# A change to a kernel

A Trainium2 kernel in raw Bass. Each change is traced through the code before it is run; then its result is given, and at the end why.

## The inputs

The reference program's inputs, by name, type and shape:

~~~text
L0_attn_a_x: float32 [4, 1024, 128]
L0_attn_a_W_kv_down: float32 [128, 128]
L0_attn_a_W_k_up: float32 [128, 128]
L0_attn_a_W_v_up: float32 [128, 128]
L0_attn_a_W_q: float32 [128, 128]
L0_attn_a_W_q_rope: float32 [128, 32]
L0_attn_a_W_k_rope: float32 [128, 32]
L0_attn_a_W_o: float32 [128, 128]
L0_attn_b_Wq: float32 [128, 128]
L0_attn_b_Wk: float32 [128, 128]
L0_attn_b_Wv: float32 [128, 128]
L0_ffn_router_w: float32 [8, 128]
L0_ffn_w1: float32 [8, 128, 512]
L0_ffn_b1: float32 [8, 512]
L0_ffn_w2: float32 [8, 512, 128]
L0_ffn_b2: float32 [8, 128]
~~~

## The kernel

This version passes the check below. Parts that the changes do not touch are left out, as marked.

~~~python
from contextlib import ExitStack
import concourse.bass as bass
from concourse import mybir
F32 = mybir.dt.float32
BF16 = mybir.dt.bfloat16
F32R = mybir.dt.float32r
I32, U32 = mybir.dt.int32, mybir.dt.uint32
ALU = mybir.AluOpType
ACT = mybir.ActivationFunctionType
AX = mybir.AxisListType
P = 128
B, T, D = 4, 1024, 128
NC = T // P
HALF = 512
# ... lines 15 to 21 left out
NE, HID = 8, 512
KH = HID // P
# ... lines 24 to 27 left out
R = 2 * NE
# ... lines 29 to 31 left out
PRIME = 2
# ... lines 33 to 36 left out
def mk_program(nc, x_in, w_kv_down, w_k_up, w_v_up, w_q, w_q_rope, w_k_rope, w_o, wq_b, wk_b, wv_b,
               router_w, w1, b1, w2, b2, cos2, sin2, out):
    ctx = ExitStack()
    with ctx:
# ... lines 41 to 54 left out
        def prime(e):
            for made in over:
                e.sem_clear(made)
            for made in fresh:
                e.sem_inc(made, PRIME)
# ... lines 60 to 65 left out
        def passed(e):
            e.sem_inc(s_passed, 1)
        x_sb = sb("x_sb", [P, B * NC, D])
        ident = sb("ident", [P, P])
# ... lines 70 to 79 left out
        b1t = sb("b1t", [P, NE * KH])
# ... lines 81 to 89 left out
        in_block = sb("in_block", [P, 4])
# ... lines 91 to 95 left out
                "found": sb("found_kept", [P, 1], I32), "last_tok": sb("last_tok_kept", [R, 1], U32)}
# ... lines 97 to 105 left out
        bank = [pb(f"bank{i}") for i in range(4)]
        wide = [pb(f"wide{i}_2") for i in range(2)]
# ... lines 108 to 112 left out
        def load():
# ... lines 114 to 116 left out
            with nc.Block() as block:
# ... lines 118 to 172 left out
                def _(e):
# ... lines 174 to 178 left out
                    e.transpose(bank[1][:, 64:64 + NE], rwn[:, :], ident[0:NE, 0:NE]).then_inc(s_t, 1)
                @block.vector
                def _(e):
# ... lines 182 to 192 left out
                    e.tensor_scalar(row_diff[:, :], row_diff[:, :], R - 1, None, ALU.bitwise_and).then_inc(s_i, 1)
# ... lines 194 to 202 left out
                    e.tensor_scalar(of_chunk[:, 2:3], of_chunk[:, 2:3], float(P // R), None, ALU.mult).then_inc(s_i, 1)
# ... lines 204 to 216 left out
        class Norm:
# ... lines 218 to 262 left out
            def scalar_evac(self, e, b, par, free, count):
                e.wait_ge(free, PRIME + count)
                for h in range(NHALF):
                    e.wait_ge(self.tr, PRIME + b * NHALF + h + 1)
                    e.activation(self.xnT_buf[par][:, h * HALF:(h + 1) * HALF], bank[h][:, :],
                                 ACT.Copy).then_inc(self.ev, 1)
        def project(latent, ahead_of):
            buf, give_back = of_phase()
            ln = Norm(buf)
            two = range(2)
# ... lines 273 to 280 left out
            s_v, s_vev, s_out = sem("v"), sem("v_ev"), [sem(f"parts_out{i}") for i in two]
# ... lines 282 to 286 left out
            with nc.Block() as block:
# ... lines 288 to 328 left out
                def _(e):
                    ln.scalar_std(e)
                    ln.scalar_evac(e, 0, 0, s_v, 0)
                    def body(b, par, ahead):
                        if latent:
                            e.wait_ge(s_v, PRIME + (b * NHALF - NHALF if not (isinstance(b, int) and b == 0) else 0))
                            for h in range(NHALF):
                                e.wait_ge(s_c, PRIME + b * NHALF + h + 1)
                                e.activation(cT[par][:, h * HALF:(h + 1) * HALF], wide[0][:, h * HALF:(h + 1) * HALF],
                                             ACT.Copy).then_inc(s_cev, 1)
                        e.wait_ge(s_out[par], PRIME + (b // 2) * 16 * dma_per_b)
                        for t in range(2):
                            if t and ahead:
                                ln.scalar_evac(e, b + 1, 1 - par, s_v, b * NHALF)
                            for h in range(NHALF):
                                n = t * NHALF + h
                                e.wait_ge(s_mm, PRIME + b * NQ + n + 1)
                                e.activation(parts[par][:, t, 0, h * HALF:(h + 1) * HALF], bank[2 + n % 2][:, :],
                                             ACT.Copy).then_inc(s_hi, 1)
                            for h in range(NHALF if not latent else 0):
                                n = t * NHALF + h
                                e.wait_ge(s_r1, PRIME + b * NQ + n + 1)
                                e.activation(parts[par][:, t, 1, h * HALF:(h + 1) * HALF], resid[:, n, :],
                                             ACT.Copy).then_inc(s_mid, 1)
                        for h in range(NHALF):
                            cols = slice(h * HALF, (h + 1) * HALF)
                            if latent:
                                e.wait_ge(s_rr, PRIME + b * NHALF + h + 1)
                                e.activation(rparts[par][:, 0, cols], rot[h][:, 0, :], ACT.Copy).then_inc(s_rhi, 1)
# ... lines 358 to 366 left out
                def _(e):
                    ln.vector_stats(e)
                    ln.vector(e, 0, 0)
                    def body(b, par, ahead):
                        if ahead:
                            ln.vector(e, b + 1, 1 - par)
                        for n in range(NQ):
                            t, h = divmod(n, NHALF)
                            e.wait_ge(s_hi, PRIME + b * NQ + n + 1)
                            if latent:
                                cols = slice(h * HALF, (h + 1) * HALF)
                                e.tensor_tensor(parts[par][:, t, 1, cols], bank[2 + n % 2][:, :],
                                                parts[par][:, t, 0, cols].bitcast(F32), ALU.subtract).then_inc(s_r1, 1)
                            else:
                                e.wait_ge(s_lo, PRIME + ((b - 1) * NQ + n + 1 if not (isinstance(b, int) and b == 0) else 0))
                                e.tensor_tensor(resid[:, n, :], bank[2 + n % 2][:, :],
                                                parts[par][:, t, 0, h * HALF:(h + 1) * HALF], ALU.subtract).then_inc(s_r1, 1)
                        if latent:
                            for h in range(NHALF):
                                e.wait_ge(s_rp, PRIME + (b * NHALF + h + 1) * 4)
                                cols = slice(h * HALF, (h + 1) * HALF)
                                e.tensor_tensor(rot[h][:, 1, :], wide[1][0:2 * DR, cols], cs[0:2 * DR, cols], ALU.mult)
                                e.tensor_tensor(rot[h][:, 2, :], wide[1][2 * DR:P, cols], cs[2 * DR:P, cols],
# ... lines 390 to 408 left out
                def _(e):
# ... lines 410 to 430 left out
                    for par in two:
                        e.wait_ge(s_out[par], PRIME + B // 2 * 16 * dma_per_b)
            give_back()
        class CausalStacks:
# ... lines 435 to 451 left out
            def load(self, e, s):
# ... lines 453 to 456 left out
                for J in range(NHALF):
                    cols = slice(J * HALF, (J + 1) * HALF)
                    for n, (of_q, of_k) in enumerate(RPAIRS):
                        for dst, t, part in ((self.q[at][:, J], 0, of_q), (self.k[at][:, :, cols], 1, of_k)):
# ... lines 461 to 463 left out
                            if self.is_new(s):
                                src = rope_dram[part, b, t * DR:(t + 1) * DR, cols].rearrange("r (o x) -> r o x", o=1)
                                e.dma_start(dst[n * DR:(n + 1) * DR, :, :].bitcast(F32),
                                            src.broadcast_to([DR, GH, HALF])).then_inc(self.s_in[at][J], 16)
        def attend_causal(stacks, results):
# ... lines 469 to 471 left out
            NP = FIRST + SECOND
# ... lines 473 to 493 left out
            stage = [buf(f"stage{i}", [P, NC, D]) for i in range(2)]
            stT = [buf(f"stT{i}", [P, HALF]) for i in range(2)]
            lent = bank[2][:, :]
# ... lines 497 to 500 left out
            s_rows, s_lent = sem("rows_out"), sem("bank_lent", False)
            LENT = {8: (13, 15, 17, 19, 21, 23), 9: (13, 15, 17, 19, 21, 23), 10: (13, 15, 17, 19, 21, 23), 11: (13, 15, 19, 21, 23),
                    12: (13, 15, 17, 19, 21, 23), 13: (13, 15, 17, 19, 21, 23), 14: (13, 15, 19), 15: (13, 15, 17, 19)}
            step_at = [NP * s + at for s, ats in LENT.items() for at in ats]
            last_of = {NP * s + ats[-1] for s, ats in LENT.items()}
            steps_of = lambda part: in_turn(part(joins[0]), part(joins[1]), part(routed), part(joins[2]))
            staged_at = {8 * NP + 5: 0, 8 * NP + 9: 1, 13 * NP + 5: 2}
            assert len(step_at) == 3 * JoinProjected.STEPS + routed.STEPS
# ... lines 509 to 525 left out
            def spare_of(w):
                G, j, sides = score_at(w)
                return next((side * HALF + HALF - P for side, (_, _, width, _) in enumerate(sides) if width < HALF), None)
# ... lines 529 to 541 left out
            with nc.Block() as block:
                @block.tensor
                def _(e):
                    def t_score(u):
                        s, J, kc, j, q0 = unit(u)
                        at = s % NBUF
                        e.matmul(bank[u % 2][:, q0:HALF], k_st[at][0:KROW, j, kc * P:(kc + 1) * P],
                                 q_st[at][0:KROW, J, j, q0:HALF], start=True, stop=True).then_inc(s_st, 1)
                    def score(w, side):
                        G, j, sides = score_at(w)
                        c, kh, width, diag = sides[side]
                        at, col = G // 2 % NBUF, side * HALF
                        if diag:
                            e.matmul(wide[w % 2][:, col + width - P:col + width], identb[:, :], mask_qk[:, :],
                                     start=True, stop=False, skip_group_check=True)
                        return e.matmul(wide[w % 2][:, col:col + width], q_st[at][0:KS, G % 2, j, c * P:(c + 1) * P],
                                        k_st[at][0:KS, j, kh * HALF:kh * HALF + width], start=not diag, stop=True,
                                        skip_group_check=True)
                    def turn_max(w):
                        G, col = turns[w]
                        return e.transpose(wide[w % 2][0:2 * GH * CPH, col:col + P], mx2[G % 2][:, :, :].rearrange("p i m -> p (i m)"),
                                           ident[:, :])
                    def weigh(quad, half):
                        for i in range(GH):
# ... lines 566 to 568 left out
                            qs = slice(mid, HALF) if half else slice(q0, mid)
                            ins = e.matmul(bank[2 + J][32 * j:32 * (j + 1), qs], vst[s % 2][:, kc, j, :], pT[:, u % NPB, qs],
                                           start=(kc == 0 and half == 0), stop=(kc == (J + 1) * CPH - 1 and half == 1),
                                           tile_position=(0, 32 * j), skip_group_check=True)
                            if half:
                                ins.then_inc(s_pv, 1)
                    steps = steps_of(lambda part: part.tensor(e))
                    for t in range(-LEAD, LAST + 10):
                        w, u = t + LEAD, 2 * t
                        tiles, scores = 0 <= t < LAST, w < LAST
                        if t - 2 in step_at:
                            e.wait_ge(s_y, PRIME + 2 * ((t - 2) // NP) + 1)
                            next(steps)
# ... lines 582 to 610 left out
                        if 0 <= t - 3 < LAST and t % 2:
# ... lines 612 to 616 left out
                            if t - 3 == begins(half_of(t - 3)) and half_of(t - 3) >= 2:
                                e.wait_ge(s_y, PRIME + half_of(t - 3) - 1)
                                if half_of(t - 3) % 2 == 0 and half_of(t - 3) // 2 - 1 in LENT:
                                    e.wait_ge(s_lent, half_of(t - 3) // 2 - 8)
# ... lines 621 to 624 left out
                        if t - 3 in ends:
                            H = ends[t - 3]
                            e.wait_ge(s_oev, PRIME + H + 1)
                            for c in range(CPH):
                                ins = e.transpose(bank[2 + H % 2][:, c * P:(c + 1) * P], o_sb[:, c * P:(c + 1) * P], ident[:, :])
                            ins.then_inc(s_ot, 1)
                @block.vector
                def _(e):
                    def keep_max(w):
                        G, col = turns[w]
                        if G >= 2:
                            e.wait_ge(s_row[G % 2], G // 2 * 16)
# ... lines 637 to 642 stand in the diff
                            e.wait_ge(s_s, w + 1)
                            if w == begins(G) and G >= 2:
                                e.wait_ge(s_m2, PRIME + G - 1)
                            at = j * CPH + c
                            if c == d:
                                ins = e.tensor_reduce(mx[G % 2][:, at:at + 1], wide[w % 2][:, 0:HALF + right], AX.X, ALU.max)
                            else:
                                e.tensor_reduce(mx[G % 2][:, at:at + 1], wide[w % 2][:, 0:left], AX.X, ALU.max)
                                ins = e.tensor_reduce(mx[G % 2][:, at + 1:at + 2], wide[w % 2][:, HALF:HALF + right], AX.X, ALU.max)
# ... lines 652 to 657 left out
                        if t - 4 in ends:
                            H = ends[t - 4]
                            e.wait_ge(s_ot, PRIME + H + 1)
                            if H >= 1:
                                e.wait_ge(s_y, PRIME + H)
                            o = bank[2 + H % 2][:, :].rearrange("p (c j r) -> p c j r", c=CPH, j=GH)
                            e.reciprocal(rsum[:, :, :, :], o[:, :, :, HD:HD + 1]).then_inc(s_ych, 1)
                            e.wait_ge(s_ych, PRIME + H + 1)
# ... lines 666 to 677 stand in the diff
                    for t in range(-LEAD, LAST + 10):
                        if 0 <= t < LAST:
                            for u in (2 * t, 2 * t + 1):
                                q0 = unit(u)[4]
                                e.wait_ge(s_st, PRIME + u + 1)
                                if u >= NPB:
                                    e.wait_ge(s_pv, PRIME + (u // GH - 1) * GH)
                                e.activation(pT[:, u % NPB, q0:HALF], bank[u % 2][:, q0:HALF], ACT.Exp, scale=scale).then_inc(s_p, 1)
                        if t - 1 in ends:
# ... lines 687 to 690 left out
                            e.activation(o_sb[:, :], bank[2 + H % 2][:, :], ACT.Copy).then_inc(s_oev, 1)
                        if t - 2 in step_at:
                            next(steps)
                @block.gpsimd
                def _(e):
# ... lines 696 to 708 left out
                    for t in range(-LEAD, LAST + 10):
# ... lines 710 to 715 left out
                        next(staging, None)
# ... lines 717 to 761 left out
        class PlainStacks:
# ... lines 763 to 775 left out
            def head_rows(self, dst, t, s, r):
                rows = qk_dram[t].rearrange("n b (g d j) t -> n (b g) d j t", g=NG, j=GH)
                which, n = [pair[t] for pair in PAIRS], 0
                while n < len(which):
# ... lines 780 to 787 left out
                    if step == 0:
                        part = part.broadcast_to([count, HD, 2, T])
# ... lines 790 to 799 left out
        def attend_plain(stacks, results):
            scale = float(HD ** -0.5)
            LEAD, NP, NBUF = 26, 16, stacks.NBUF
# ... lines 803 to 823 left out
            routed = Router(buf, 0, wide[1][:, HALF:2 * HALF], wide[0][:, HALF:2 * HALF], results)
# ... lines 825 to 847 left out
            with nc.Block() as block:
                @block.tensor
                def _(e):
                    def t_score(u):
                        s, J, kc, j = unit(u)
                        r, jj, at = j // 2, j % 2, s % NBUF
                        e.matmul(bank[u % 2][:, :], k_st[at][64 * r:64 * r + KROW, jj, kc * P:(kc + 1) * P],
                                 q_st[at][64 * r:64 * r + KROW, jj, J * HALF:(J + 1) * HALF],
                                 start=True, stop=True, tile_position=(64 * r, 0)).then_inc(s_st, 1)
                    def score(w, r):
                        s, G, pair, c, kh = score_at(w)
                        at, q0 = s % NBUF, (G % 2) * HALF + c * P
                        e.matmul(wide[w % 2][:, r * HALF:(r + 1) * HALF], q_st[at][64 * r:64 * r + MROW, pair, q0:q0 + P],
                                 k_st[at][64 * r:64 * r + MROW, pair, kh * HALF:(kh + 1) * HALF],
                                 start=True, stop=True, tile_position=(64 * r, 0)).then_inc(s_s, 1)
                    def weigh(quad, half):
                        for i in range(GH):
                            u = quad * GH + i
                            s, J, kc, j = unit(u)
                            qs = slice(half * HALF // 2, (half + 1) * HALF // 2)
                            ins = e.matmul(bank[2 + J][32 * j:32 * (j + 1), qs], vst[s % 2][:, kc, j, :], pT[:, u % NPB, qs],
                                           start=(kc == 0 and half == 0), stop=(kc == NC - 1 and half == 1),
                                           tile_position=(0, 32 * j), skip_group_check=True)
                            if half:
                                ins.then_inc(s_pv, 1)
                    steps = in_turn(join.tensor(e), routed.tensor(e))
                    for t in range(-LEAD, LAST + 8):
# ... lines 875 to 896 left out
                        if 0 <= t - 2 < LAST:
                            quad, half = divmod(t - 2, 2)
# ... lines 899 to 902 left out
                            if half == 0:
                                e.wait_ge(s_p, PRIME + (quad + 1) * GH)
                            weigh(quad, half)
                        H = ends_half(t, 3)
                        if H is not None:
                            e.wait_ge(s_oev, PRIME + H + 1)
                            for c in range(CPH):
                                ins = e.transpose(bank[2 + H % 2][:, c * P:(c + 1) * P], o_sb[:, c * P:(c + 1) * P], ident[:, :])
                            ins.then_inc(s_ot, 1)
                        G = turns_max(t)
                        if G is not None:
# ... lines 914 to 916 left out
                            e.matmul(bank[2 + G % 2][0:GH * 3 * CPH, 0:P], mx3[G % 2][:, :, :, :].rearrange("p j i c -> p (j i c)"),
# ... lines 918 to 920 left out
                        if t >= BEGIN:
                            next(steps, None)
                    drain(steps)
                @block.vector
                def _(e):
                    steps = by_step(in_turn(join.vector(e), routed.vector(e)))
                    for t in range(-LEAD, LAST + 8):
                        w = t + LEAD
                        if w < LAST:
                            s, G, pair, c, kh = score_at(w)
                            e.wait_ge(s_s, 2 * w + 2)
                            e.tensor_reduce(mx[G % 2][:, kh, pair:GH:2, c], wide[w % 2][:, :].rearrange("p (r k) -> p r k", r=2),
# ... lines 933 to 940 left out
                        if H is not None:
# ... lines 942 to 944 left out
                            o = bank[2 + H % 2][:, :].rearrange("p (c j r) -> p c j r", c=CPH, j=GH)
# ... lines 946 to 948 left out
                            e.tensor_tensor(dst.rearrange("p c (j d) -> p c j d", j=GH), o[:, :, :, 0:HD],
                                            rsum[:, :, :, :].broadcast_to([P, CPH, GH, HD]), ALU.mult).then_inc(s_y, 1)
# ... lines 951 to 954 left out
                    drain(steps)
                @block.scalar
                def _(e):
                    steps = in_turn(join.scalar(e), routed.scalar(e))
                    for t in range(-LEAD, LAST + 8):
                        if 0 <= t < LAST:
                            for u in (2 * t, 2 * t + 1):
# ... lines 962 to 964 left out
                                e.activation(pT[:, u % NPB, :], bank[u % 2][:, :], ACT.Exp, scale=scale).then_inc(s_p, 1)
                        H = ends_half(t, 1)
                        if H is not None:
# ... lines 968 to 970 left out
                            e.activation(o_sb[:, :], bank[2 + H % 2][:, :], ACT.Copy).then_inc(s_oev, 1)
                        G = turns_max(t)
                        if G is not None:
# ... lines 974 to 976 left out
                            e.activation(nmp[G % 2][:, :], bank[2 + G % 2][0:GH * 3 * CPH, 0:P], ACT.Copy).then_inc(s_m, 1)
                        if t >= BEGIN:
                            next(steps, None)
                    drain(steps)
# ... lines 981 to 1038 left out
        class JoinProjected:
# ... lines 1040 to 1066 left out
            def scalar(self, e):
                for q in range(2):
                    e.wait_ge(self.t, PRIME + self.n + q + 1)
                    e.activation(self.stT[q][:, :], self.turned[:, :], ACT.Copy).then_inc(self.ev, 1)
# ... lines 1071 to 1113 left out
        def drain(steps):
            for _ in steps:
# ... lines 1116 to 1119 left out
        class Router:
            STEPS = 30
            def __init__(self, buf, h, side, counts, kept):
                self.h, self.side = h, side
                self.stats, self.lnv = buf(f"stats{h}", [P, 2 * NC, 6]), buf(f"lnv{h}", [P, 5, 2 * NC])
                self.xn_buf = [buf(f"xn{h}{i}", [P, NC, D]) for i in range(2)]
# ... lines 1126 to 1130 left out
                self.found, self.taken = kept["found"] if kept else buf(f"found{h}", [P, 1], I32), buf(f"taken{h}", [P, 1], I32)
# ... lines 1132 to 1136 left out
                self.last_tok = kept["last_tok"] if kept else buf(f"last_tok{h}", [R, 1], U32)
                self.both, self.slot, self.gres = buf(f"both{h}", [P, P]), buf(f"slot{h}", [P, P]), buf(f"gres{h}", [P, NC, R])
# ... lines 1139 to 1148 left out
            def vector(self, e):
# ... lines 1150 to 1173 left out
                mark(e.tensor_scalar(lnv[:, 1, :], lnv[:, 1, :], 1.0 / D, EPS, ALU.mult, ALU.add))
# ... lines 1175 to 1194 left out
                mb = self.m.rearrange("p (n o) -> p n o", o=1).broadcast_to([P, 2 * NC, NE])
# ... lines 1196 to 1203 left out
                mark(e.memset(self.found[:, :], 0))
                yield
                e.wait_ge(self.t, PRIME + 1)
                then(e.tensor_copy(self.byrow[:, :], self.side[:, 0:P]))
# ... lines 1208 to 1213 left out
                for i in range(NDIGIT):
                    if i == 0:
                        reach(digit_units[:, 0, :])
                    else:
                        then(e.scalar_tensor_tensor(self.trials[:, :], digit_units[:, i, :], self.taken[:, 0:1],
                                                    self.found[:, :].broadcast_to([P, 3]), ALU.bitwise_xor, ALU.bitwise_xor))
                        reach(self.trials)
                        mark(e.tensor_tensor(self.found[:, :], self.found[:, :], self.taken[:, :], ALU.bitwise_xor))
# ... lines 1222 to 1227 left out
                then(e.tensor_tensor(self.found[:, :], self.found[:, :], self.taken[:, :], ALU.bitwise_xor))
                threshold = self.found[:, 0:1].bitcast(F32)
# ... lines 1230 to 1252 left out
                rows = slice(h * R, (h + 1) * R)
                e.wait_ge(self.gt, PRIME + 1)
                e.wait_ge(self.g, PRIME + 2)
                then(e.tensor_scalar(slot_of[:, :, rows], self.side[:, 0:P].rearrange("p (c r) -> p c r", c=NC), -1.0, None, ALU.add))
                gates = self.side[:, P:2 * P].rearrange("p (c r) -> p c r", c=NC)
# ... lines 1258 to 1266 left out
                e.tensor_copy(self.last_tok[:, :], totals[0:R, 8:9]).then_inc(self.last_at, 1)
                e.wait_ge(self.last_at, PRIME + 1)
                yield
            def scalar(self, e):
# ... lines 1271 to 1274 left out
                for q in range(4):
                    e.wait_ge(self.tr, PRIME + q + 1)
                    e.activation(self.xnT[q % 2][:, :], self.side[:, :], ACT.Copy).then_inc(self.ev, 1)
# ... lines 1278 to 1284 left out
            def tensor(self, e):
                yield
                yield
                for q in range(4):
                    e.wait_ge(self.xn, PRIME + q + 1)
                    for c in range(CPH):
                        ins = e.transpose(self.side[:, c * P:(c + 1) * P], self.xn_of(q, c), ident[:, :])
# ... lines 1292 to 1300 left out
                e.transpose(self.side[:, 0:P], self.prob.rearrange("p c b e -> p (c b e)"), ident[:, :]).then_inc(self.t, 1)
# ... lines 1302 to 1311 left out
                e.transpose(self.side[:, 0:P], self.slot[:, :], ident[:, :])
                e.transpose(self.side[:, P:2 * P], self.gate[:, :], ident[:, :]).then_inc(self.gt, 1)
# ... lines 1314 to 1317 left out
        def ffn(last, first_half):
            buf, give_back = of_phase()
            two = range(2)
            w1b, w2b = buf("w1b", [P, NE, HID]), buf("w2b", [P, NE, KH, D])
            half = [first_half, Router(buf, 1, side, bank[1], None)]
            join = JoinPlain(1) if last else JoinProjected(3, buf("stage", [P, NC, D]), [buf(f"stT{i}", [P, HALF]) for i in two], bank[1], side)
            picks = [[buf(f"picks{i}{b}", [P, NC, 2 * P], BF16) for b in two] for i in two]
            fsb, idxf, gpart = buf("fsb", [P, NMH, NFACT]), buf("idxf", [P, NMH]), buf("gpart", [P, NMH])
            idx = [buf(f"idx{i}", [P, NMH], U32) for i in range(4)]
            gsl = [buf(f"gsl{i}", [P, NMH, 1]) for i in range(4)]
            xg = [buf(f"xg{i}", [P, NMH, D]) for i in two]
# ... lines 1329 to 1336 stand in the diff
            s_g = [sem(f"gathered{i}", False) for i in two]
            s_gl = [sem(f"last_gathered{h}", False) for h in two]
            s_sc = [sem(f"added{b}", False) for b in two]
            s_tr, s_xev, s_h, s_a = sem("turned"), sem("turned_ev"), sem("hidden"), sem("gelu")
            s_y, s_yev, s_yl = sem("expert_out"), sem("gated"), sem("last_out")
            s_lt, s_ltev, s_ylT, s_ylr, s_blk = (sem(n) for n in ("last_turned", "last_ev", "last_kept", "last_by_row", "last_blocks"))
# ... lines 1343 to 1355 stand in the diff
            assert sum(sum(n) for n in per_slot.values()) == Router.STEPS
            def advance(steps, n, slot):
                for _ in range(per_slot[n][slot] if n in per_slot else 0):
                    next(steps)
            with nc.Block() as block:
                @block.sync
                def _(e):
                    prime(e)
                    e.sem_inc(s_primed, 1)
                    def weights(ex):
                        e.dma_start(w1b[:, ex, :], w1[ex]).then_inc(s_w[ex], 16)
                        e.dma_start(w2b[:, ex, :, :], w2[ex].rearrange("(k p) d -> p k d", p=P)).then_inc(s_w[ex], 16)
                    weights(0)
                    weights(1)
                    for h in two:
# ... lines 1371 to 1374 left out
                        for ex in range(2 + 3 * h, 5 + 3 * h):
                            weights(ex)
                    for b in two:
                        e.wait_ge(half[1].xn, PRIME + 2 * (b + 1))
                        e.dma_start(rows_of(xn_dram[1], b), half[1].xn_buf[b][:, :, :]).then_inc(s_rows, 16)
                    for h in two:
# ... lines 1381 to 1386 stand in the diff
                                e.dma_start(out[2 * h + b].rearrange("(c p) d -> p c d", p=P), x_rows(2 * h + b)).then_inc(s_out, 16)
                    if last:
                        e.wait_ge(s_out, PRIME + 16 * B)
                @block.gpsimd
                def _(e):
                    def gather(n):
                        h = n // NE
                        if n == NE:
                            e.wait_ge(s_rows, PRIME + 32)
                            e.wait_ge(half[h].last_at, PRIME + 1)
                        if n % NE == 0:
                            e.indirect_dma_start(xl[h][:, :], None, xn_dram[h],
                                                 bass.IndirectOffsetOnAxis(ap=half[h].last_tok[:, 0:1], axis=0)).then_inc(s_gl[h], 16)
# ... lines 1400 to 1406 left out
                    def scatter(n):
# ... lines 1408 to 1410 left out
                        for b in two:
# ... lines 1412 to 1420 left out
                    for n in range(UNITS):
                        if n == NE - 1:
                            gather(NE)
                        elif n + 2 < UNITS and not NE <= n + 2 <= NE + 1:
# ... lines 1425 to 1429 left out
                def _(e):
                    def read_slots(n):
                        h, ex = divmod(n, NE)
                        e.wait_ge(s_pick, PRIME + n + 1)
                        if n == NE:
                            e.wait_ge(half[h].known, PRIME + 1)
                        e.wait_ge(s_f, PRIME + n)
                        for b in two:
                            for hh in two:
                                for c in range(NC):
                                    ins = e.matmul(facts_ps[:, 2 * b + hh, 0:NFACT], picks[n % 2][b][:, c, hh * P:(hh + 1) * P],
                                                   facts[:, c, h * R + b * NE + ex, :], start=(c == 0), stop=(c == NC - 1))
                        ins.then_inc(s_pk, 1)
                    def turn_last(h):
                        e.wait_ge(s_gl[h], 16)
                        e.wait_ge(s_xev, PRIME + h * NE)
# ... lines 1446 to 1460 stand in the diff
                                 start=False, stop=True, tile_position=(2 * R * r, 0), skip_group_check=True).then_inc(s_fin, 1)
                    e.wait_ge(s_primed, 1 + last)
                    other, added = half[1].tensor(e), join.tensor(e)
                    next(added)
                    read_slots(0)
                    for _ in range(2):
                        next(added, None)
                    read_slots(1)
                    for n in range(UNITS):
                        h, ex = divmod(n, NE)
                        if ex == 0:
# ... lines 1472 to 1474 left out
                        for m in range(NMH):
                            ins = e.transpose(bank[0][:, m * P:(m + 1) * P], xg[n % 2][:, m, :], ident[:, :])
# ... lines 1477 to 1479 left out
                        elif 0 < n < UNITS - 2 and not NE <= n + 2 <= NE + 1:
                            read_slots(n + 2)
                        advance(other, n, 0)
                        if n < NE:
# ... lines 1484 to 1491 stand in the diff
                            read_slots(2)
                        advance(other, n, 1)
                        if n == NE - 1:
# ... lines 1495 to 1506 stand in the diff
                                ins = e.matmul(y_ps[:, m * P:(m + 1) * P], hT[:, k, m * P:(m + 1) * P],
                                               w2b[:, ex, k, :], start=(k == 0), stop=(k == KH - 1))
# ... lines 1509 to 1529 stand in the diff
                    other = half[1].scalar(e)
                    added = join.scalar(e)
                    for _ in range(3):
                        next(added, None)
                    for n in range(UNITS):
# ... lines 1535 to 1561 stand in the diff
                def _(e):
                    def pick(n):
                        h, ex = divmod(n, NE)
                        if n >= 2:
                            e.wait_ge(s_pk, PRIME + n - 1)
                        for b in two:
                            for c in range(NC):
                                row = h * R + b * NE + ex
# ... lines 1570 to 1572 left out
                    def index(n):
# ... lines 1574 to 1578 left out
                        e.tensor_tensor(gpart[:, :], fsb[:, :, 2], fsb[:, :, 3], ALU.add).then_inc(s_fch, 1)
                        if n >= 4:
                            for b in two:
                                e.wait_ge(s_sc[b], 32 * (n - 3))
                        e.wait_ge(s_fch, PRIME + 2 * n + 2)
# ... lines 1584 to 1595 stand in the diff
                        e.wait_ge(s_back[h], PRIME + 32)
                        e.wait_ge(s_fin, PRIME + 4 * h + q + 1)
                        rows = x_sb[:, h * 2 * NC:(h + 1) * 2 * NC, :].rearrange("p (b r c) d -> p r c b d", b=2, c=2)[:, q]
                        e.tensor_tensor(rows, fin_bank[h][q].rearrange("p (c b d) -> p c b d", c=2, b=2), rows, ALU.add).then_inc(s_add, 1)
                    other, added = by_step(half[1].vector(e)), by_step(join.vector(e))
                    pick(0)
                    next(added)
                    index(0)
                    pick(1)
                    for _ in range(3):
                        next(added, None)
                    index(1)
                    pick(2)
                    for n in range(UNITS):
                        h, ex = divmod(n, NE)
# ... lines 1611 to 1620 left out
                        elif n + 2 < UNITS and not NE <= n + 2 <= NE + 1:
                            index(n + 2)
                        advance(other, n, 1)
                        if n + 3 < UNITS and not NE <= n + 3 <= NE + 3:
# ... lines 1625 to 1630 left out
                            drain(other)
                        e.wait_ge(s_y, PRIME + n + 1)
                        if n >= 2:
                            for b in two:
                                e.wait_ge(s_sc[b], 32 * (n - 1))
# ... lines 1636 to 1647 stand in the diff
        buf, give_back = of_phase()
        causal_stacks = CausalStacks(buf)
        project(True, causal_stacks)
        routed = attend_causal(causal_stacks, kept)
        give_back()
        ffn(False, routed)
        buf, give_back = of_phase()
# ... lines 1655 to 1668 left out
def kernel(**inputs):
# ... lines 1670 to 1679 left out
    args.append(nc.dram_tensor("out_0", (B, T, D), F32, kind="ExternalOutput").ap())
# ... lines 1681 to 1683 left out
~~~

## The check

Each version is built for the chip and then run in the instruction-level simulator with its race detector on. The run must end, and the outputs must be finite and agree with the reference within bounds. A version can fail by a data race, a semaphore race, a deadlock, NaN or inf, wrong values, a read of memory that it has not written, or a refusal by the build. The simulator fills memory that was never written with NaN and refuses most reads of bytes that still belong to an earlier tile.

## Change 1, to the kernel above

~~~diff
--- before.py
+++ after.py
@@ -637,6 +637,12 @@
                         e.tensor_copy(nmp[G % 2][:, :], wide[w % 2][0:2 * GH * CPH, col:col + P]).then_inc(s_m, 1)
                     steps = steps_of(lambda part: part.vector(e))
                     for t in range(-LEAD, LAST + 10):
+                        if t - 2 in step_at:
+                            next(steps)
+                            if t - 2 in last_of:
+                                e.sem_inc(s_lent, 1)
+                        if t in step_at:
+                            next(steps)
                         w = t + LEAD
                         if w < LAST:
                             G, j, ((c, _, left, _), (d, _, right, _)) = score_at(w)
@@ -666,12 +672,6 @@
                             dst = y_all[:, H // 2 // NG, H // 2 % NG, H % 2 * CPH:(H % 2 + 1) * CPH, :]
                             e.tensor_tensor(dst.rearrange("p c (j d) -> p c j d", j=GH), o[:, :, :, 0:HD],
                                             rsum[:, :, :, :].broadcast_to([P, CPH, GH, HD]), ALU.mult).then_inc(s_y, 1)
-                        if t - 2 in step_at:
-                            next(steps)
-                            if t - 2 in last_of:
-                                e.sem_inc(s_lent, 1)
-                        if t in step_at:
-                            next(steps)
                 @block.scalar
                 def _(e):
                     steps = steps_of(lambda part: part.scalar(e))
@@ -1329,8 +1329,8 @@
             yg = [buf(f"yg{i}", [P, NMH, D]) for i in two]
             xgT = [buf(f"xgT{i}", [P, HALF]) for i in two]
             hT = buf("hT", [P, KH, HALF])
-            xl, xlT = [buf(f"xl{h}", [R, D]) for h in two], [buf(f"xlT{h}", [P, 2, NE]) for h in two]
-            hl, ylT = buf("hl", [P, KH, 2]), [buf(f"ylT{h}", [P, NC, 2, NE]) for h in two]
+            xl, xlT = [buf(f"xl{h}", [R, D]) for h in two], buf("xlT", [P, NE, 2, 2])
+            hl, ylT = buf("hl", [P, KH, 4]), [buf(f"ylT{h}", [P, NC, 2, NE]) for h in two]
             yl_blk = [buf(f"yl_blk{h}", [P, 4, D]) for h in two]
             s_base, s_w, s_rows = [sem(f"base_out{h}") for h in two], [sem(f"weights{ex}") for ex in range(NE)], sem("rows_out")
             s_pick, s_pk, s_f, s_fch, s_ix, s_gk = (sem(n) for n in ("picks", "picks_read", "slot_facts", "facts_chain", "indices", "gates"))
@@ -1343,13 +1343,13 @@
             s_fin, s_add = sem("bias"), sem("bias_added")
             s_back, s_out = [sem(f"back{h}") for h in two], sem("out")
             UNITS = 2 * NE
-            TILES = KH + 1
+            tiles_to = lambda n: n * KH + max(n - NE, 0)
             facts_ps = misc[:, 0:NMH * 8].rearrange("p (m f) -> p m f", f=8)
             y_ps = bank[2]
-            ylT_ps = bank[3][:, 0:2 * NE].rearrange("p (e b) -> p e b", b=2)
-            yl_ps = bank[3][:, P:2 * P]
+            ylT_ps = bank[3][:, 0:4 * NE].rearrange("p (h e b) -> p h e b", h=2, b=2)
+            yl_ps = [bank[3][:, (1 + h) * P:(2 + h) * P] for h in two]
             tile_bank = (wide[0][:, 0:HALF], wide[0][:, HALF:2 * HALF])
-            fin_bank = ((side, side, side, side), (wide[0][:, 0:HALF], wide[0][:, HALF:2 * HALF], bank[0][:, :], bank[1][:, :]))
+            fin_bank = ((wide[0][:, 0:HALF], wide[0][:, HALF:2 * HALF], bank[0][:, :], bank[1][:, :]),) * 2
             rows_of = lambda ap, b: ap[b * T:(b + 1) * T, :].rearrange("(c p) d -> p c d", p=P)
             x_rows = lambda b: x_sb[:, b * NC:(b + 1) * NC, :]
             per_slot = {0: (0, 0, 1, 1), 1: (2, 2, 2, 2), 2: (1, 1, 1, 1), 3: (1, 1, 1, 1), 4: (1, 1, 1, 1), 5: (1, 1, 1, 1), 6: (1, 1, 1, 1)}
@@ -1381,6 +1381,7 @@
                         for b in two:
                             e.wait_ge(s_sc[b], 32 * NE * (h + 1))
                             e.dma_start(x_rows(2 * h + b), rows_of(acc_dram[h], b)).then_inc(s_back[h], 16)
+                    for h in two:
                         if last:
                             for b in two:
                                 e.wait_ge(s_add, PRIME + 4 * (h + 1))
@@ -1446,15 +1447,15 @@
                         e.transpose(bank[0][:, 0:R], xl[h][:, :], ident[0:R, 0:R]).then_inc(s_lt, 1)
                         e.wait_ge(s_ltev, PRIME + h + 1)
                     def turn_out(h):
-                        e.wait_ge(s_ylT, PRIME + h + 1)
-                        e.transpose(yl_ps, ylT[h].rearrange("p c b e -> p (c b e)"), ident[:, :]).then_inc(s_ylr, 1)
+                        e.wait_ge(s_ylT, PRIME + 2)
+                        e.transpose(yl_ps[h], ylT[h].rearrange("p c b e -> p (c b e)"), ident[:, :]).then_inc(s_ylr, 1)
                     def tile_free(i):
                         if i >= 2:
                             e.wait_ge(s_a, PRIME + i - 1)
                     def finish(h, r):
                         to, rows = fin_bank[h][r], slice(2 * R * r, 2 * R * (r + 1))
-                        if h == 0 and r:
-                            e.wait_ge(s_add, PRIME + r)
+                        if h:
+                            e.wait_ge(s_add, PRIME + r + 1)
                         e.matmul(to, half[h].gate[rows, :], b2blk[rows, :, :].rearrange("p j d -> p (j d)"),
                                  start=True, stop=False, tile_position=(2 * R * r, 0), skip_group_check=True)
                         e.matmul(to, half[h].last_one[rows, :], yl_blk[h][rows, :, :].rearrange("p j d -> p (j d)"),
@@ -1484,8 +1485,8 @@
                             e.wait_ge(s_w[ex], PRIME + 32)
                         e.wait_ge(s_xev, PRIME + n + 1)
                         for k in range(KH):
-                            tile_free(n * TILES + k)
-                            e.matmul(tile_bank[(n * TILES + k) % 2], w1b[:, ex, k * P:(k + 1) * P], xgT[n % 2][:, :],
+                            tile_free(tiles_to(n) + k)
+                            e.matmul(tile_bank[(tiles_to(n) + k) % 2], w1b[:, ex, k * P:(k + 1) * P], xgT[n % 2][:, :],
                                      start=True, stop=True).then_inc(s_h, 1)
                         if n == 0:
                             drain(added)
@@ -1495,12 +1496,13 @@
                             read_slots(NE)
                         if n == NE:
                             read_slots(NE + 2)
-                        tile_free(n * TILES + KH)
-                        for k in range(KH):
-                            ins = e.matmul(tile_bank[(n * TILES + KH) % 2][:, 2 * k:2 * k + 2], w1b[:, ex, k * P:(k + 1) * P],
-                                           xlT[h][:, :, ex], start=True, stop=True)
-                        ins.then_inc(s_h, 1)
-                        e.wait_ge(s_a, PRIME + n * TILES + KH)
+                        if h:
+                            tile_free(tiles_to(n) + KH)
+                            for k in range(KH):
+                                ins = e.matmul(tile_bank[(tiles_to(n) + KH) % 2][:, 4 * k:4 * k + 4], w1b[:, ex, k * P:(k + 1) * P],
+                                               xlT[:, ex, :, :].rearrange("p h b -> p (h b)"), start=True, stop=True)
+                            ins.then_inc(s_h, 1)
+                        e.wait_ge(s_a, PRIME + tiles_to(n) + KH)
                         e.wait_ge(s_yev, PRIME + n)
                         for m in range(NMH):
                             for k in range(KH):
@@ -1509,21 +1511,20 @@
                             if m == 1:
                                 advance(other, n, 2)
                         ins.then_inc(s_y, 1)
-                        e.wait_ge(s_a, PRIME + n * TILES + KH + 1)
-                        if n == NE:
-                            e.wait_ge(s_blk, PRIME + 1)
-                        for k in range(KH):
-                            ins = e.matmul(ylT_ps[:, ex, :], w2b[:, ex, k, :], hl[:, k, :], start=(k == 0), stop=(k == KH - 1))
-                        ins.then_inc(s_yl, 1)
+                        if h:
+                            e.wait_ge(s_a, PRIME + tiles_to(n) + KH + 1)
+                            for k in range(KH):
+                                ins = e.matmul(ylT_ps[:, :, ex, :], w2b[:, ex, k, :], hl[:, k, :].rearrange("p (h b) -> p h b", h=2),
+                                               start=(k == 0), stop=(k == KH - 1))
+                            ins.then_inc(s_yl, 1)
                         advance(other, n, 3)
-                        if ex == NE - 1:
-                            turn_out(h)
-                        if 11 <= n < 15:
-                            finish(0, n - 11)
+                    for h in two:
+                        turn_out(h)
                     e.wait_ge(s_blk, PRIME + 2)
-                    e.wait_ge(s_a, PRIME + UNITS * TILES)
-                    for q in range(4):
-                        finish(1, q)
+                    e.wait_ge(s_a, PRIME + tiles_to(UNITS))
+                    for h in two:
+                        for q in range(4):
+                            finish(h, q)
                 @block.scalar
                 def _(e):
                     e.wait_ge(s_primed, 1 + last)
@@ -1535,27 +1536,28 @@
                         h, ex = divmod(n, NE)
                         if ex == 0:
                             e.wait_ge(s_lt, PRIME + h + 1)
-                            e.activation(xlT[h].rearrange("p b e -> p (b e)"), bank[0][:, 0:R], ACT.Copy).then_inc(s_ltev, 1)
+                            e.activation(xlT[:, :, h, :], bank[0][:, 0:R].rearrange("p (b e) -> p e b", b=2), ACT.Copy).then_inc(s_ltev, 1)
                         e.wait_ge(s_tr, PRIME + n + 1)
                         if n >= 2:
-                            e.wait_ge(s_h, PRIME + (n - 2) * TILES + KH)
+                            e.wait_ge(s_h, PRIME + tiles_to(n - 2) + KH)
                         e.activation(xgT[n % 2][:, :], bank[0][:, :], ACT.Copy).then_inc(s_xev, 1)
                         advance(other, n, 0)
                         for k in range(KH):
                             if k == 0:
                                 e.wait_ge(s_y, PRIME + n)
-                            e.wait_ge(s_h, PRIME + n * TILES + k + 1)
-                            e.activation(hT[:, k, :], tile_bank[(n * TILES + k) % 2], ACT.Gelu,
+                            e.wait_ge(s_h, PRIME + tiles_to(n) + k + 1)
+                            e.activation(hT[:, k, :], tile_bank[(tiles_to(n) + k) % 2], ACT.Gelu,
                                          bias=b1t[:, ex * KH + k:ex * KH + k + 1]).then_inc(s_a, 1)
                         if n == 0:
                             drain(added)
                         advance(other, n, 1)
-                        e.wait_ge(s_h, PRIME + (n + 1) * TILES)
-                        e.wait_ge(s_yl, PRIME + n)
-                        for k in range(KH):
-                            ins = e.activation(hl[:, k, :], tile_bank[(n * TILES + KH) % 2][:, 2 * k:2 * k + 2], ACT.Gelu,
-                                               bias=b1t[:, ex * KH + k:ex * KH + k + 1])
-                        ins.then_inc(s_a, 1)
+                        if h:
+                            e.wait_ge(s_h, PRIME + tiles_to(n + 1))
+                            e.wait_ge(s_yl, PRIME + ex)
+                            for k in range(KH):
+                                ins = e.activation(hl[:, k, :], tile_bank[(tiles_to(n) + KH) % 2][:, 4 * k:4 * k + 4], ACT.Gelu,
+                                                   bias=b1t[:, ex * KH + k:ex * KH + k + 1])
+                            ins.then_inc(s_a, 1)
                         advance(other, n, 2)
                         advance(other, n, 3)
                 @block.vector
@@ -1584,12 +1586,9 @@
                         e.tensor_copy(idx[n % 4][:, :], idxf[:, :]).then_inc(s_ix, 1)
                         e.tensor_tensor(gsl[n % 4][:, :, 0], gpart[:, :], fsb[:, :, 4], ALU.add).then_inc(s_gk, 1)
                     def blocks(h):
-                        e.wait_ge(s_yl, PRIME + NE * (h + 1))
-                        e.tensor_copy(ylT[h][:, :, :, :], ylT_ps.rearrange("p e (o b) -> p o b e", o=1).broadcast_to([P, NC, 2, NE])
-                                      ).then_inc(s_ylT, 1)
-                        e.wait_ge(s_ylr, PRIME + h + 1)
+                        e.wait_ge(s_ylr, PRIME + 2)
                         for j in range(4):
-                            ins = e.tensor_scalar(yl_blk[h][:, j, :], yl_ps, in_block[:, j:j + 1], half[h].found[:, 0:1].bitcast(F32),
+                            ins = e.tensor_scalar(yl_blk[h][:, j, :], yl_ps[h], in_block[:, j:j + 1], half[h].found[:, 0:1].bitcast(F32),
                                                   ALU.mult, ALU.mult)
                         ins.then_inc(s_blk, 1)
                     def add_bias(h, q):
@@ -1636,12 +1635,15 @@
                         e.wait_ge(s_gk, PRIME + n + 1)
                         e.tensor_tensor(yg[n % 2][:, :, :], y_ps[:, :].rearrange("p (m d) -> p m d", m=NMH),
                                         gsl[n % 4][:, :, :].broadcast_to([P, NMH, D]), ALU.mult).then_inc(s_yev, 1)
-                        if ex == NE - 1:
-                            blocks(h)
-                        if 11 <= n < 15:
-                            add_bias(0, n - 11)
-                    for q in range(4):
-                        add_bias(1, q)
+                    e.wait_ge(s_yl, PRIME + NE)
+                    for h in two:
+                        e.tensor_copy(ylT[h][:, :, :, :], ylT_ps[:, h].rearrange("p e (o b) -> p o b e", o=1).broadcast_to([P, NC, 2, NE])
+                                      ).then_inc(s_ylT, 1)
+                    for h in two:
+                        blocks(h)
+                    for h in two:
+                        for q in range(4):
+                            add_bias(h, q)
             give_back()
         misc, side = wide[1][:, 0:HALF], wide[1][:, HALF:2 * HALF]
         load()
~~~

### Trace

1. Hunks in order.
- `attend_causal`, vector: the two `next(steps)` calls and `e.sem_inc(s_lent, 1)` move from the loop's end to its start, ahead of the reductions of `wide[w % 2]`.
- `ffn` buffers: `xlT` becomes one `[P, NE, 2, 2]`, `hl` `[P, KH, 4]`.
- `TILES` becomes `tiles_to`; `ylT_ps` takes bank[3] columns 0:32, `yl_ps[h]` columns 128:256 and 256:384; `fin_bank` is wide[0]'s halves, bank[0] and bank[1] for both h.
- Sync: both `s_back` loads come before the output loop.
- Tensor: `turn_out`, `finish`, tile numbers, last-slot matmuls only when h is 1, all finishing after the unit loop.
- Scalar: `xlT` layout, tile numbers, `hl` only when h is 1.
- Vector: `blocks` and `add_bias` after the unit loop.

2. Can the moved vector steps deadlock? Tensor at loop t runs `e.wait_ge(s_y, PRIME + 2 * ((t - 2) // NP) + 1)` and then its step. The visible layout (4 heads, two units per t, CPH = 4, 4 and 8 key chunks) gives FIRST = 8, SECOND = 16, NP = 24. For s = 8 the first lent offset is 13, so tensor's step is in loop offset 15. It needs s_y for half 16, whose last t is offset 7; vector raises it in the `t - 4 in ends` block at offset 12. The earliest moved step is in vector offset 13. That increment is already in the queue ahead of the step, so this wait closes. At s = 15 the offsets are the same.

3. Can tensor be held before its step by a reduction now behind the vector step? A score tile reuses `wide[w % 2]`, so it needs the reduction two tiles back. A vector step at loop t that needs tensor's step of loop t leaves reduction w-1 and earlier in front of it. Even if it needed tensor to leave loop t+1, score w+1 needs only reduction w-1. Weighing half 2s+1 begins in tensor offset 11 and asks for s_y of half 2s-1, raised at vector offset 4. Half 2s+2 begins in tensor offset 27 and asks for s_y of half 2s, raised at 12. Neither waits on the moved region. The waits of tensor lines 582 to 610 and the bodies of the joins are left out, so the `turn_max` side cannot be fully closed from print.

4. s_lent: with last offset 23 it is raised at vector offset 25, after `next(steps)` as before; tensor asks in loop offset 27, when half 18 begins, for 18 // 2 - 8 = 1. Value and partner are unchanged. Moving it earlier does not place it before its own step.

5. Tile numbers. `tiles_to(0)` = 0, `tiles_to(1)` = 4, `tiles_to(7)` = 28, `tiles_to(8)` = 32, `tiles_to(9)` = 37, `tiles_to(15)` = 67, `tiles_to(16)` = 72. Tensor raises s_h four times per unit for n < 8 and five times after: 32 + 40 = 72. Scalar raises s_a the same number. `tile_free(i)` waits for PRIME + i - 1, which is tile i-2, the previous owner of bank i % 2. At n = 8 tiles are 32..36; tile 37 of unit 9 waits for s_a 36, so tile 35 is evacuated. Scalar's small tile at n = 8 waits for s_h 37, exactly its tile.

6. Scalar's reuse of `xgT`: n = 9 waits for `tiles_to(7) + KH` = 32, the end of unit 7's tiles; n = 10 waits for 36, unit 8's four wide tiles. Both cover the readers. `hT` still waits for s_y n at k = 0. Tensor's expert output waits for s_a `tiles_to(n) + KH`, at n = 15 71, all four chunks.

7. Who writes `xlT` before its first read at n = 8? Scalar writes `xlT[:, :, 0, :]` at n = 0 and `xlT[:, :, 1, :]` at n = 8, from bank[0][:, 0:16] viewed as p e b; both sides are [P, 8, 2]. `turn_last(1)` ends with `e.wait_ge(s_ltev, PRIME + h + 1)`, covering both writes. Each expert's four columns are in (h b) order and contiguous. Weights and b1 depend only on ex, and `w1b` and `w2b` hold all NE experts, so half 0's last tokens meet the right expert eight units later.

8. PSUM for the small tile: four matmuls write columns 4k:4k+4 with start and stop each. A start clears bits, not data (the Trainium skill's page "PSUM — Partial Sum Buffer"), and no group stays open, so earlier columns survive. `hl` keeps (h b).

9. `ylT_ps[:, :, ex, :]` is [P, 2, 2] at offsets 16h + 2ex + b, and the moving operand is [P, 2, 2]. Accumulation over four k opens and closes before the next ex. Is `hl` overwritten early? Scalar waits for s_yl PRIME + ex: 0 at n = 8, 7 at n = 15. Tensor waits for s_a `tiles_to(n) + KH + 1`, 37 at n = 8 and 72 at n = 15. Both directions hold.

10. The tail in bank[3]: vector waits for s_yl PRIME + 8, the total, then copies both `ylT[h]`. `ylT_ps[:, h]` is p e b, matching the destination's order after rearrange and broadcast. Tensor waits for s_ylT PRIME + 2 before either transpose, so vector's reads of bank[3] are over when tensor writes it. Vector waits for s_ylr PRIME + 2, both transposes, before reading. This matters because that page calls same-bank, same-quadrant concurrency a collision. The dropped `s_blk` wait at n == NE guarded a bank rewrite that no longer exists.

11. `finish`: waits for s_blk PRIME + 2 and s_a 72 free both halves of wide[0]. Bank[0]'s last reader is the xgT copy of n = 15, already waited through s_xev. Bank[1] belongs to join and router, whose vector steps are drained before s_blk. `finish(0, r)` uses four banks for four row tiles at partitions 0, 32, 64, 96, so different row tiles never share a bank. `finish(1, r)` waits for s_add PRIME + r + 1, which is `add_bias(0, r)` complete. s_fin reaches 8, s_add 8.

12. Cycle at the tail? Vector's `add_bias(0, 0)` needs s_back[0] and s_fin 1; s_back needs scatters, which need s_yev of the units already issued. Sync no longer waits for s_add before loading half 1; that load waits for s_sc at 512, all scatters. Outputs wait for s_add 4 and 8. No cycle. Stores for h = 0 touch rows 0..1, apart from half 1's load.

13. Do half 0's `gate`, `last_one` and `found` live until the tail? They were already read at n = 11..14, after `drain(other)`; half 1 is given `None` for kept and names its own buffers. Vector work printed after n = 14 writes none of them.

14. Space: `xlT` stays at 128 bytes, `hl` grows from 32 to 64. The total cannot be formed.

15. Weighing: no printed line opens a race or a wrong index. The riskiest new access is the pair of transposes into bank[3] beside the `ylT_ps` copies, closed by `e.wait_ge(s_ylT, PRIME + 2)`. What remains is a cycle through the unprinted step bodies after the move in `attend_causal`, possible but not supported by the counts. The forecast is a pass.

Verdict before the run: it passes the check (chance of passing: 83 in 100).

### Result

The version passed the check.

## Why change 1 passed

A near version failed with a data race:

~~~text
PsumBankConflict: PSUM bank conflict (core 0): PE WRITE(bank3) and the earlier DVE READ(bank3) both use PSUM bank 3, partitions 0-31, and nothing orders them: the earlier instruction is DVE instruction #1469 and engine PE is only synchronized with DVE instructions through #1468.
Prior Instruction I-14300 : DVE TensorCopy out=[dt.float32@ylT1_82_set:[[128, 128], [1, 128]]] in=[dt.float32@bank3_set+16:[[512, 128], [0, 8], [1, 2], [2, 8]]]  update:S[last_kept_138]++1
[cut]
~~~

From that version to this one:

~~~diff
--- before.py
+++ after.py
@@ -1448,5 +1448,5 @@
                         e.wait_ge(s_ltev, PRIME + h + 1)
                     def turn_out(h):
-                        e.wait_ge(s_ylT, PRIME + h + 1)
+                        e.wait_ge(s_ylT, PRIME + 2)
                         e.transpose(yl_ps[h], ylT[h].rearrange("p c b e -> p (c b e)"), ident[:, :]).then_inc(s_ylr, 1)
                     def tile_free(i):
@@ -1587,5 +1587,5 @@
                         e.tensor_tensor(gsl[n % 4][:, :, 0], gpart[:, :], fsb[:, :, 4], ALU.add).then_inc(s_gk, 1)
                     def blocks(h):
-                        e.wait_ge(s_ylr, PRIME + h + 1)
+                        e.wait_ge(s_ylr, PRIME + 2)
                         for j in range(4):
                             ins = e.tensor_scalar(yl_blk[h][:, j, :], yl_ps[h], in_block[:, j:j + 1], half[h].found[:, 0:1].bitcast(F32),
~~~

The riskiest place is the tail, where both halves share bank[3]. Vector copies `ylT_ps[:, 0]`, then `ylT_ps[:, 1]`, and tensor transposes into `yl_ps[0]` and `yl_ps[1]` of the same bank. The columns are disjoint, but the Trainium skill's page "PSUM — Partial Sum Buffer" says that two engines in one bank and quadrant collide whatever the columns.

`e.wait_ge(s_ylT, PRIME + 2)` makes both copies finish before the first transpose. The near version waited for `PRIME + h + 1`, so `turn_out(0)` needed only the first copy. Its message names DVE #1469, a TensorCopy from `bank3_set+16` into `ylT1_82_set`, which is the h = 1 copy, while PE is synchronized only through #1468. The PE write's line is cut; it is likely the transpose of `turn_out(0)`.

`e.wait_ge(s_ylr, PRIME + 2)` in `blocks` guards the other direction. With `PRIME + h + 1`, vector could read `yl_ps[0]` while tensor wrote `yl_ps[1]`. No message shows that pair; with only that line weakened, not run.

On a chip. No chip run of this version is shown, and a pass in the simulator leaves that open.

The trace in hindsight. The forecast was right, and step 10 decided it: it closes both directions on bank[3]. Step 13 is false in part: "They were already read at n = 11..14" does not hold for `found`. The old `blocks(0)` read it under `if ex == NE - 1`, at n = 7; only `gate` and `last_one` were read at 11 to 14. Its "after `drain(other)`" rests on a condition in left-out lines. Steps 2 and 3 left a cycle through unprinted step bodies open; the pass settles that in the simulator only. The other recounted numbers hold: 72 tiles, 37 for unit 9, `s_sc` at 512.

To carry over. When work for two halves is batched so that their reads and writes share one PSUM bank, check that each engine is ordered after every access that the other has issued before in that bank and quadrant (here, in bank[3], the other's whole batch), not only after its own half's, even where the columns are disjoint.
